# A change to a kernel

A Trainium2 kernel in raw Bass. Each change is traced through the code before it is run; then its result is given, and at the end why.

## The inputs

From the reference program:

~~~python
kernel_name = 'mk_gnn_resnorm_d1_gnn_r8_0c96a6'
_drawn_inputs = setup_inputs
def setup_inputs(seed: int=0):
    np.random.seed(seed)
    _w = jnp.asarray
    def _rec_inputs():
        import jax
        import jax.numpy as jnp
        _gk = jax.random.key(seed)
        x = -0.0006008 + 1.001 * jax.random.normal(jax.random.fold_in(_gk, 1), (6250, 128), jnp.float32)
        src = jax.random.randint(jax.random.fold_in(_gk, 2), (200000,), 0, 6250, jnp.int32)
        dst = jax.random.randint(jax.random.fold_in(_gk, 3), (200000,), 0, 6250, jnp.int32)
        _o = jnp.argsort(dst, stable=True)
        src = src[_o]
        dst = dst[_o]
        edge_type_65 = jax.random.randint(jax.random.fold_in(_gk, 12), (200000,), 0, 65, jnp.int32)
        return (x, src, dst, edge_type_65)
    x, src, dst, edge_type_65 = _rec_inputs()
    def _L0_gnn_setup():
        import jax, jax.numpy as jnp
        import numpy as np
        EPS = 1e-05
        key = jax.random.key(seed)
        ks = jax.random.split(key, 10)
        N, E, F_IN, F_OUT, R = (2500, 80000, 128, 128, 65)
        x = jax.random.normal(ks[0], (N, F_IN), dtype=jnp.float32)
        edge_index = jax.random.randint(ks[1], (2, E), 0, N, dtype=jnp.int64)
        edge_type = jax.random.randint(ks[2], (E,), 0, R, dtype=jnp.int64)
        s = 1.0 / np.sqrt(F_IN)
        W_rel = jax.random.normal(ks[3], (R, F_IN, F_OUT), dtype=jnp.float32) * s
        W_root = jax.random.normal(ks[4], (F_IN, F_OUT), dtype=jnp.float32) * s
        bias = jax.random.normal(ks[5], (F_OUT,), dtype=jnp.float32) * s
        W_res = jax.random.normal(ks[6], (F_IN, F_OUT), dtype=jnp.float32) * s
        b_res = jax.random.normal(ks[7], (F_OUT,), dtype=jnp.float32) * s
        gamma = jnp.ones((F_OUT,), dtype=jnp.float32)
        beta = jnp.zeros((F_OUT,), dtype=jnp.float32)
        return {'x': x, 'edge_index': edge_index, 'edge_type': edge_type, 'W_rel': W_rel, 'W_root': W_root, 'bias': bias, 'W_res': W_res, 'b_res': b_res, 'gamma': gamma, 'beta': beta}
    _L0_gnn_all = _L0_gnn_setup()
    _L0_gnn_in = {k: v for k, v in _L0_gnn_all.items() if k in ('W_rel', 'W_root', 'bias', 'W_res', 'b_res', 'gamma', 'beta')}
    del _L0_gnn_all
    return {'x': x, 'src': src, 'dst': dst, 'edge_type_65': edge_type_65, 'L0_gnn_W_rel': _L0_gnn_in['W_rel'], 'L0_gnn_W_root': _L0_gnn_in['W_root'], 'L0_gnn_bias': _L0_gnn_in['bias'], 'L0_gnn_W_res': _L0_gnn_in['W_res'], 'L0_gnn_b_res': _L0_gnn_in['b_res'], 'L0_gnn_gamma': _L0_gnn_in['gamma'], 'L0_gnn_beta': _L0_gnn_in['beta']}
def setup_inputs(seed=0):
    import zlib
    import numpy as np
    out = dict(_drawn_inputs(seed))
    spreads = {'L0_gnn_gamma': (1.0, 0.2), 'L0_gnn_beta': (0.0, 0.1)}
    factors = {}
    for name, (base, spread) in spreads.items():
        noise = np.random.default_rng([zlib.crc32(name.encode()), seed]).standard_normal(out[name].shape)
        drawn = base * np.exp(spread * noise) if base else spread * noise
        out[name] = jnp.asarray(drawn.astype(out[name].dtype))
    for name, factor in factors.items():
        out[name] = (out[name] * factor).astype(out[name].dtype)
    return out
~~~

## The kernel

This version passes the check below. Parts that the changes do not touch are left out, as marked.

~~~python
from contextlib import ExitStack
import concourse.bass as bass
from concourse import mybir
import numpy as np
F32 = mybir.dt.float32
BF16 = mybir.dt.bfloat16
I32 = mybir.dt.int32
ALU = mybir.AluOpType
ACT = mybir.ActivationFunctionType
AX = mybir.AxisListType
P = 128
CH = 16
WIN = 80
GE = P * CH
RPM = 4
EPS = 1e-5
def ceil_div(a, b):
    return -(-a // b)
def gnn(nc, x, src, dst, et, w_rel, w_root, bias, w_res, b_res, gamma, beta, out):
    N, F = x.shape
    E = src.shape[0]
    R = w_rel.shape[0]
    assert F == P and w_rel.shape[1] == P and w_rel.shape[2] == P
    NT = ceil_div(N, P)
    NLAST = N - (NT - 1) * P
    G = ceil_div(E, GE)
    ELAST = E - (G - 1) * GE
    PLAST = ELAST // CH
    assert ELAST % CH == 0 and G % 2 == 0 and NT % 2 == 1 and G == 2 * NT
    PASSES = ceil_div(N, WIN)
    NPIECE = R // RPM
    assert R == NPIECE * RPM + 1 and NPIECE % 4 == 0
    HC = N + WIN
# ... lines 34 to 40 stand in the diff
    etpad = nc.dram_tensor("etpad", (G * GE,), BF16, kind="Internal").ap()
    ytab_tiles = ytab.rearrange("(t p r) f -> t p (r f)", p=P, r=R)
    etpad_rows = etpad.rearrange("(g e) -> g e", e=GE)
    with ExitStack() as ctx:
        def sb(name, shape, dt):
            return ctx.enter_context(nc.sbuf_tensor(name, shape, dt))
        def pb(name, shape, dt):
            return ctx.enter_context(nc.psum_tensor(name, shape, dt))
        def sem(name):
            return ctx.enter_context(nc.semaphore(name))
        wall = sb("wall", [P, R * F], F32)
        stage = sb("stage", [P, 2, R * F], F32)
        H = sb("H", [P, HC], F32)
        CT = sb("CT", [R, HC], F32)
        srcs = sb("srcs", [P, G * CH], I32)
        dsts = sb("dsts", [P, G * CH], I32)
        ets = sb("ets", [P, G * CH], I32)
        et16 = sb("et16", [P, G * CH], BF16)
        drow = sb("drow", [1, G], F32)
        basec = sb("basec", [P, G], F32)
# ... lines 61 to 67 stand in the diff
        cinv = sb("cinv", [R, 2, 3, WIN], BF16)
        xt_in = sb("xt_in", [P, 2, F], F32)
        xT = [sb(f"xT{s}", [P, P], F32) for s in range(2)]
        wroot = sb("wroot", [P, F], F32)
        wres = sb("wres", [P, F], F32)
        ident = sb("ident", [P, P], F32)
        ones = sb("ones", [P, P], F32)
        iota_n = sb("iota_n", [P, WIN], F32)
        iota_r = sb("iota_r", [P, R], F32)
        pidx = sb("pidx", [P, 1], F32)
# ... lines 78 to 103 stand in the diff
        et16_done = sem("et16_done")
        etpad_in_dram = sem("etpad_in_dram")
        base_row = sem("base_row")
        base_ps = sem("base_ps")
        bad_rdy = sem("bad_rdy")
        bad_ps = sem("bad_ps")
        flag_rdy = sem("flag_rdy")
        dve_step = sem("dve_step")
        x_in = [sem(f"x_in{s}") for s in range(2)]
        xT_ps = sem("xT_ps")
        xT_rdy = sem("xT_rdy")
        piece_ps = sem("piece_ps")
        piece_out = sem("piece_out")
        root_done = sem("root_done")
        root_out = sem("root_out")
        tab_out = [sem(f"tab_out{s}") for s in range(2)]
        oh_rdy = sem("oh_rdy")
        cnt_ps = sem("cnt_ps")
        cnt_add = sem("cnt_add")
        cnt_step = sem("cnt_step")
        etb_in = [sem(f"etb_in{s}") for s in range(2)]
        idx_rdy = sem("idx_rdy")
        prep_step = sem("prep_step")
# ... lines 127 to 130 left out
        sp_turn = sem("sp_turn")
        gathered = [sem(f"gathered{s}") for s in range(2)]
        msg_ps = sem("msg_ps")
        msg_add = sem("msg_add")
# ... lines 135 to 150 stand in the diff
            return v.rearrange("(p a) -> p a", a=1)
        def grp(t, g):
            return t[:, bass.ds(g * CH, CH)]
        def both_paths(eng, fast, general):
            eng.wait_ge(flag_rdy, 1)
            bad = eng.value_load(flag[0:1, 0:1], min_val=0, max_val=P)
# ... lines 157 to 160 left out
        def general_passes(eng, one_pass, before_pass):
            with eng.Fori(0, PASSES) as p:
                one_pass(p)
# ... lines 164 to 193 stand in the diff
                    sp.wait_ge(xT_ps, i + 1)
                    sp.sem_inc(sp_turn)
# ... lines 196 to 208 stand in the diff
                if not first:
                    sp.wait_ge(rel_rdy, p * G + g - 1)
                    sp.sem_inc(sp_turn)
                sp.dma_start(etb[:, s, :], etpad_rows[bass.ds(g, 1), :].to_broadcast([R, GE])).then_inc(etb_in[s], 16)
# ... lines 213 to 218 left out
            def general_after(p):
# ... lines 220 to 224 left out
            def load_res(b, s):
                if isinstance(b, int) and b == NB - 1:
                    sp.dma_start(xin[s][:, 0:BG - 1, :], rows(x, b, BG - 1)).then_inc(xr_in[s], 16)
                    sp.dma_start(xin[s][0:NLAST, BG - 1, :], x[(NT - 1) * P:N, :]).then_inc(xr_in[s], 16)
                else:
                    sp.dma_start(xin[s], rows(x, b, BG)).then_inc(xr_in[s], 16)
            sp.wait_ge(norm_rdy, 1)
            load_res(0, 0)
# ... lines 233 to 243 stand in the diff
            sp.wait_ge(o_out[(NB - 1) % 2], 16 * ((NB + 1) // 2 + 1))
            sp.wait_ge(o_out[NB % 2], 16 * (NB // 2))
        @block.gpsimd
        def _(pool):
            nc.gpsimd.memset(ets[:, (G - 1) * CH:G * CH], -1).then_inc(padded, 1)
# ... lines 249 to 259 left out
            nc.gpsimd.iota(pidx[:], [[1, 1]], base=0, channel_multiplier=1,
                           allow_small_or_imprecise_dtypes=True).then_inc(consts, 1)
            nc.gpsimd.iota(passb[:], [[WIN, PASSES]], base=0, channel_multiplier=0,
                           allow_small_or_imprecise_dtypes=True).then_inc(consts, 1)
            nc.gpsimd.memset(CT[:], 0.0).then_inc(consts, 1)
            nc.gpsimd.memset(H[:, NT * P:HC], 0.0).then_inc(consts, 1)
# ... lines 266 to 272 stand in the diff
                    pool.wait_ge(msg_ps, p * G + g - 1)
                pool.sem_inc(pool_turn)
                for k in range(CH):
# ... lines 276 to 284 left out
            def general_after(p):
                pool.wait_ge(msg_add, (p + 1) * G)
                pool.sem_inc(pool_turn)
# ... lines 288 to 317 stand in the diff
                                         start=True, stop=True)
# ... lines 319 to 358 stand in the diff
                for b in range(4):
                    if not first:
                        pe.wait_ge(wts_rdy, (p * G + g - 1) * CH + 4 * b + 4)
                    for k in range(4 * b, 4 * b + 4):
                        for part in range(3):
                            ins = nc.tensor.matmul(bank[b][:, (k - 4 * b) * WIN:(k - 4 * b + 1) * WIN],
                                                   rel[:, k, :], cinv[:, s, part, :],
                                                   start=(part == 0), stop=(part == 2))
                    ins.then_inc(look_ps, 1)
            def messages(p, g, s, first2):
                pe.wait_ge(gathered[s], (p * (G // 2) + (g - s) // 2 + 1) * 16 * CH if not isinstance(g, int)
                           else p * (G // 2) * 16 * CH + (g // 2 + 1) * 16 * CH)
                if not first2:
                    pe.wait_ge(msg_add, p * G + g - 1)
                for k in range(CH):
                    pe.wait_ge(wts_rdy, (p * G + g) * CH + k + 1)
# ... lines 375 to 414 stand in the diff
                                         ACT.Copy).then_inc(piece_out, 1)
                act.wait_ge(root_done, i + 1)
# ... lines 417 to 424 stand in the diff
                for s in range(2):
                    tile(2 * j + s, s, False)
            tile(NT - 1, 0, False)
# ... lines 428 to 495 stand in the diff
                return basec[:, bass.ds(g, 1)]
            def count_pass(p, base_of, col_of):
# ... lines 498 to 512 stand in the diff
                base = base_of(g)
                if not first2:
# ... lines 515 to 521 stand in the diff
                nc.vector.reciprocal(cf[:, 1, :], cf[:, 0, :]).then_inc(prep_step, 1)
                dve.wait_ge(prep_step, n + 3)
                nc.vector.tensor_copy(cinv[:, s, 0, :], cf[:, 1, :]).then_inc(prep_step, 1)
                dve.wait_ge(prep_step, n + 4)
                nc.vector.tensor_tensor(cf[:, 2, :], cf[:, 1, :], cinv[:, s, 0, :], ALU.subtract
# ... lines 527 to 539 left out
            def weigh(p, g, s):
                for k in range(CH):
                    if k % 4 == 0:
                        dve.wait_ge(look_ps, (p * G + g) * 4 + k // 4 + 1)
                    nc.vector.scalar_tensor_tensor(
                        out=wts[:, s, k, :], in0=iota_n[:], scalar=dloc2[:, s, k:k + 1],
                        in1=bank[k // 4][:, (k % 4) * WIN:(k % 4 + 1) * WIN],
                        op0=ALU.is_equal, op1=ALU.mult).then_inc(wts_rdy, 1)
            def add_messages(p, g, s, base, first):
                if not first:
                    dve.wait_ge(msg_add, p * G + g)
# ... lines 551 to 586 stand in the diff
            dve.wait_ge(dve_step, k0)
            nc.vector.bn_aggr(col(MV, 2), bst[:].rearrange("p c s -> p (c s)")).then_inc(dve_step, 1)
            dve.wait_ge(dve_step, k0 + 1)
            nc.vector.tensor_scalar(col(STD), col(MV + 1), EPS, None, ALU.add).then_inc(norm_rdy, 1)
            dve.wait_ge(std_rdy, 1)
            nc.vector.reciprocal(col(SCL), col(STD)).then_inc(dve_step, 1)
            dve.wait_ge(dve_step, k0 + 2)
            nc.vector.tensor_tensor(col(SCL), col(SCL), col(GAM), ALU.mult).then_inc(dve_step, 1)
            dve.wait_ge(dve_step, k0 + 3)
# ... lines 596 to 644 stand in the diff
    import numpy as _np
    import concourse.bacc as _bacc
    from concourse import mybir as _mybir
# ... lines 648 to 658 left out
~~~

## The check

Each version is built for the chip and then run in the instruction-level simulator with its race detector on. The run must end, and the outputs must be finite and agree with the reference within bounds. A version can fail by a data race, a semaphore race, a deadlock, NaN or inf, wrong values, a read of memory that it has not written, or a refusal by the build. The simulator fills memory that was never written with NaN and refuses most reads of bytes that still belong to an earlier tile.

## Change 1, to the kernel above

~~~diff
--- before.py
+++ after.py
@@ -34,7 +34,7 @@
     assert HC >= NT * P
     BG = 7
     NB = NT // BG
-    assert NB * BG == NT and NB >= 2
+    assert NB * BG == NT and NB > 3
     BNC = 250
     assert N % BNC == 0
     ytab = nc.dram_tensor("ytab", (NT * P * R, F), F32, kind="Internal").ap()
@@ -61,7 +61,9 @@
         passb = sb("passb", [P, PASSES], F32)
         dloc2 = sb("dloc2", [P, 2, CH], F32)
         idx = [sb(f"idx{s}", [P, CH], I32) for s in range(2)]
-        etb = sb("etb", [R, 2, GE], BF16)
+        onehot_n = [sb(f"onehot_n{s}", [P, CH, WIN], BF16) for s in range(2)]
+        onehot_r = [sb(f"onehot_r{s}", [P, CH, R], BF16) for s in range(2)]
+        dcnt = sb("dcnt", [P, 2, CH], F32)
         rel1h = sb("rel1h", [R, 2, GE], BF16)
         wts = sb("wts", [P, 2, CH, WIN], F32)
         cf = sb("cf", [R, 4, WIN], F32)
@@ -78,26 +80,24 @@
         cols = sb("cols", [P, 16], F32)
         flag = sb("flag", [1, 1], I32)
         bst = sb("bst", [P, N // BNC, 6], F32)
-        wts_flat = wts[:].rearrange("p s k w -> p (s k w)")
-        onehot_n = [wts_flat[:, s * CH * WIN:s * CH * WIN + CH * WIN // 2].bitcast(BF16)
-                    .rearrange("p (k w) -> p k w", w=WIN) for s in range(2)]
-        onehot_r = [wts_flat[:, s * CH * WIN + CH * WIN // 2:s * CH * WIN + CH * WIN // 2 + CH * R // 2].bitcast(BF16)
-                    .rearrange("p (k r) -> p k r", r=R) for s in range(2)]
+        etb = wall[0:R, 0:GE].bitcast(BF16).rearrange("r (s e) -> r s e", s=2)
         ys = [stage[:, s, 0:CH * F].rearrange("p (k f) -> p k f", f=F) for s in range(2)]
         xin = [stage[:, s, 2 * BG * F:3 * BG * F].rearrange("p (t f) -> p t f", f=F) for s in range(2)]
-        zo = [stage[:, s, 3 * BG * F:4 * BG * F].rearrange("p (t f) -> p t f", f=F) for s in range(2)]
         oo = [stage[:, s, 4 * BG * F:5 * BG * F].rearrange("p (t f) -> p t f", f=F) for s in range(2)]
-        lst = [stage[:, s, 6 * BG * F:6 * BG * F + BG * 6].rearrange("p (t c) -> p t c", c=6) for s in range(2)]
-        lmv = [stage[:, s, 6 * BG * F + 64:6 * BG * F + 64 + BG * 2].rearrange("p (t c) -> p t c", c=2)
-               for s in range(2)]
-        lrs = [stage[:, s, 6 * BG * F + 96:6 * BG * F + 96 + 3 * BG].rearrange("p (c t) -> p c t", c=3)
-               for s in range(2)]
-        B_BIAS, B_RES, GAM, BET, BSUM, MX, MN, BAD, MV, STD, SCL, SHF = 0, 1, 2, 3, 4, 5, 6, 7, 8, 10, 11, 12
+        NS = 3
+        lst = sb("lst", [P, NS, BG, 6], F32)
+        lmv = sb("lmv", [P, NS, BG, 2], F32)
+        lrs = sb("lrs", [P, NS, 4, BG], F32)
+        (B_BIAS, B_RES, GAM, BET, BSUM, BAD, MV, STD, SCL, SHF) = (0, 1, 2, 3, 4, 5, 6, 8, 9, 10)
+        LO, HI, TWO_ON, ONE_ON = 11, 12, 13, 14
         bank = [pb(f"bank{i}", [P, 512], F32) for i in range(4)]
         root_ps = pb("root_ps", [P, 512], F32)
         tr_ps = pb("tr_ps", [P, 512], F32)
         acc_ps = [pb(f"acc_ps{i}", [P, 512], F32) for i in range(2)]
-        loaded = {n: sem("loaded_" + n) for n in ("src", "dst", "et", "wrel", "small")}
+        cnt_acc = [tr_ps[0:R, 0:WIN], root_ps[0:R, 0:WIN]]
+        last_banks = [bank[0], bank[1], bank[2], bank[3], root_ps, tr_ps]
+        loaded = {n: sem("loaded_" + n) for n in ("src", "dst", "et", "wroot", "small")}
+        wrel_in = [sem(f"wrel_in{q}") for q in range(4)]
         padded = sem("padded")
         pads_in = sem("pads_in")
         consts = sem("consts")
@@ -135,16 +135,17 @@
         norm_rdy = sem("norm_rdy")
         std_rdy = sem("std_rdy")
         relu_rdy = sem("relu_rdy")
-        tr_done = sem("tr_done")
-        z_add = sem("z_add")
-        fin_step = sem("fin_step")
+        sum_ps = sem("sum_ps")
+        row_step = sem("row_step")
         lv_rdy = sem("lv_rdy")
         lstd_rdy = sem("lstd_rdy")
+        lnorm_rdy = sem("lnorm_rdy")
         o_rdy = sem("o_rdy")
         xr_in = [sem(f"xr_in{s}") for s in range(2)]
         o_out = [sem(f"o_out{s}") for s in range(2)]
         block = ctx.enter_context(nc.Block())
-        NC_SMALL = 7
+        def rows_ps(b, t):
+            return last_banks[2 * (b % NS) + t // 4][:, t % 4 * P:(t % 4 + 1) * P]
         def col(c, n=1):
             return cols[:, c:c + n]
         def colvec(v):
@@ -164,30 +165,38 @@
                 before_pass(p)
         @block.sync
         def _(sp):
-            for n, t, v in (("dst", dsts, dst), ("et", ets, et), ("src", srcs, src)):
+            def load_x(i, s):
+                sp.dma_start(xt_in[:, s, :], x[bass.ds(i * P, P), :]).then_inc(x_in[s], 16)
+            load_x(0, 0)
+            qc = NPIECE // 4 * RPM
+            for q in range(4):
+                lo, hi = q * qc, (q + 1) * qc if q < 3 else R
+                sp.dma_start(wall[:, lo * F:hi * F].rearrange("p (r f) -> p r f", f=F),
+                             w_rel[lo:hi, :, :].rearrange("r p f -> p r f")).then_inc(wrel_in[q], 16)
+            sp.dma_start(wroot[:], w_root).then_inc(loaded["wroot"], 16)
+            sp.dma_start(wres[:], w_res).then_inc(loaded["wroot"], 16)
+            for c, v in ((B_BIAS, bias), (B_RES, b_res), (GAM, gamma), (BET, beta)):
+                sp.dma_start(col(c), colvec(v)).then_inc(loaded["small"], 16)
+            load_x(1, 1)
+            for n, t, v in (("et", ets, et), ("dst", dsts, dst), ("src", srcs, src)):
                 full = v[0:(G - 1) * GE].rearrange("(g p k) -> p g k", p=P, k=CH)
                 sp.dma_start(t[:, 0:(G - 1) * CH].rearrange("p (g k) -> p g k", k=CH), full).then_inc(loaded[n], 16)
                 sp.wait_ge(padded, 2)
                 sp.dma_start(t[0:PLAST, (G - 1) * CH:G * CH],
                              v[(G - 1) * GE:E].rearrange("(p k) -> p k", k=CH)).then_inc(loaded[n], 16)
-            def load_x(i, s):
-                sp.dma_start(xt_in[:, s, :], x[bass.ds(i * P, P), :]).then_inc(x_in[s], 16)
-            load_x(0, 0)
-            sp.dma_start(wroot[:], w_root).then_inc(loaded["small"], 16)
-            sp.dma_start(wres[:], w_res).then_inc(loaded["small"], 16)
-            for c, v in ((B_BIAS, bias), (B_RES, b_res), (GAM, gamma), (BET, beta)):
-                sp.dma_start(col(c), colvec(v)).then_inc(loaded["small"], 16)
-            sp.dma_start(wall[:].rearrange("p (r f) -> p r f", f=F),
-                         w_rel.rearrange("r p f -> p r f")).then_inc(loaded["wrel"], 16)
             sp.wait_ge(et16_done, 1)
             sp.dma_start(etpad.rearrange("(g p k) -> p g k", p=P, k=CH),
                          et16[:].rearrange("p (g k) -> p g k", k=CH)).then_inc(etpad_in_dram, 16)
-            load_x(1, 1)
+            half = NPIECE // 2 * RPM * F
             def store_tile(i, s):
+                tile = ytab_tiles[bass.ds(i, 1), :, :].rearrange("t p c -> (t p) c")
+                sp.wait_ge(piece_out, i * NPIECE + NPIECE // 2)
+                sp.sem_inc(sp_turn)
+                sp.dma_start(tile[:, 0:half], stage[:, s, 0:half]).then_inc(tab_out[s], 16)
                 sp.wait_ge(piece_out, (i + 1) * NPIECE)
                 sp.wait_ge(root_out, i + 1)
                 sp.sem_inc(sp_turn)
-                sp.dma_start(ytab_tiles[bass.ds(i, 1), :, :].rearrange("t p c -> (t p) c"), stage[:, s, :]).then_inc(tab_out[s], 16)
+                sp.dma_start(tile[:, half:], stage[:, s, half:]).then_inc(tab_out[s], 16)
             with sp.Fori(0, (NT - 3) // 2) as j:
                 for s in range(2):
                     i = 2 * j + s
@@ -196,13 +205,13 @@
                     load_x(i + 2, s)
                     store_tile(i, s)
             for i in range(NT - 3, NT):
+                if i + 2 < NT:
+                    sp.wait_ge(xT_ps, i + 1)
                 if i + 2 < NT - 1:
-                    sp.wait_ge(xT_ps, i + 1)
                     load_x(i + 2, i % 2)
                 elif i + 2 == NT - 1:
-                    sp.wait_ge(xT_ps, i + 1)
                     sp.wait_ge(padded, 3)
-                    sp.dma_start(xt_in[0:NLAST, i % 2, :], x[i * P + 2 * P:N, :]).then_inc(x_in[i % 2], 16)
+                    sp.dma_start(xt_in[0:NLAST, i % 2, :], x[(NT - 1) * P:N, :]).then_inc(x_in[i % 2], 16)
                 store_tile(i, i % 2)
             sp.wait_ge(etpad_in_dram, 16)
             def load_etb(p, g, s, first):
@@ -233,11 +242,12 @@
             load_res(1, 1)
             for b in range(NB):
                 s = b % 2
+                if b + 2 < NB:
+                    sp.wait_ge(sum_ps, (b + 1) * BG)
+                    load_res(b + 2, s)
                 sp.wait_ge(o_rdy, b + 1)
                 if b < NB - 1:
                     sp.dma_start(rows(out, b, BG), oo[s]).then_inc(o_out[s], 16)
-                    if b + 2 < NB:
-                        load_res(b + 2, s)
                 else:
                     sp.dma_start(rows(out, b, BG - 1), oo[s][:, 0:BG - 1, :]).then_inc(o_out[s], 16)
                     sp.dma_start(out[(NT - 1) * P:N, :], oo[s][0:NLAST, BG - 1, :]).then_inc(o_out[s], 16)
@@ -266,7 +276,7 @@
             pool.wait_ge(xT_ps, NT - 2)
             nc.gpsimd.memset(xt_in[:, (NT - 1) % 2, :], 0.0).then_inc(padded, 1)
             for s in range(2):
-                pool.wait_ge(tab_out[s], 16 * ((NT + 1 - s) // 2))
+                pool.wait_ge(tab_out[s], 32 * ((NT + 1 - s) // 2))
             def gather(p, g, s, first):
                 pool.wait_ge(idx_rdy, p * G + g + 1)
                 if not first:
@@ -288,30 +298,31 @@
             both_paths(pool, lambda: gather_pass(0), lambda: general_passes(pool, gather_pass, general_after))
         @block.tensor
         def _(pe):
-            pe.wait_ge(base_row, 1)
-            pe.wait_ge(consts, 2)
-            nc.tensor.matmul(tr_ps[:, 256:256 + G], ones[0:1, :], drow[:], start=True, stop=True).then_inc(base_ps, 1)
-            pe.wait_ge(bad_rdy, 1)
-            nc.tensor.matmul(tr_ps[0:1, 384:385], col(BAD), ones[:, 0:1], start=True, stop=True).then_inc(bad_ps, 1)
-            pe.wait_ge(flag_rdy, 1)
+            def spread_bases():
+                pe.wait_ge(base_row, 1)
+                nc.tensor.matmul(acc_ps[0][:, 0:G], ones[0:1, :], drow[:], start=True, stop=True).then_inc(base_ps, 1)
+            def sum_bad():
+                pe.wait_ge(bad_rdy, 1)
+                nc.tensor.matmul(acc_ps[0][0:1, G:G + 1], col(BAD), ones[:, 0:1], start=True, stop=True).then_inc(bad_ps, 1)
             def transpose_x(i, s, first, last):
                 pe.wait_ge(x_in[s], 8 * (i - s) + 16)
                 if not first:
                     pe.wait_ge(xT_rdy, i)
                 nc.tensor.transpose(tr_ps[:, 0:P], xt_in[:, s, :], ident[:]).then_inc(xT_ps, 1)
-            def table_tile(i, s, first, last, count):
+            def table_tile(i, s, first, last):
                 if not last:
                     transpose_x(i + 1, 1 - s, False, False)
                 pe.wait_ge(xT_rdy, i + 1)
                 for q in range(NPIECE):
                     if not (first and q < 4):
                         pe.wait_ge(piece_out, i * NPIECE + q - 3)
+                    if first and q % 4 == 0:
+                        pe.wait_ge(wrel_in[q // 4], 16)
                     nc.tensor.matmul(bank[q % 4][:], xT[s][:], wall[:, q * 512:(q + 1) * 512],
                                      start=True, stop=True).then_inc(piece_ps, 1)
-                    if count and q in (5, 13):
-                        u = q // 8
-                        count_group(0, 2 * i + u, u, first and u == 0)
-                    if q == 7:
+                    if q == 13:
+                        if first:
+                            pe.wait_ge(loaded["wroot"], 32)
                         if not first:
                             pe.wait_ge(root_out, i)
                         nc.tensor.matmul(root_ps[:, P:2 * P], xT[s][:], wall[:, NPIECE * 512:],
@@ -319,40 +330,33 @@
                         nc.tensor.matmul(root_ps[:, 0:P], wroot[:], xT[s][:], start=True, stop=False)
                         nc.tensor.matmul(root_ps[:, 0:P], wres[:], xT[s][:], start=False,
                                          stop=True).then_inc(root_done, 1)
-            def count_group(p, g, s, first):
+            def count_group(p, g, s, first2):
                 pe.wait_ge(oh_rdy, p * G + g + 1)
-                if not first:
-                    pe.wait_ge(cnt_add, p * G + g)
+                if not first2:
+                    pe.wait_ge(cnt_add, p * G + g - 1)
                 for k in range(CH):
-                    ins = nc.tensor.matmul(acc_ps[0][0:R, 0:WIN], onehot_r[s][:, k, :], onehot_n[s][:, k, :],
+                    ins = nc.tensor.matmul(cnt_acc[s], onehot_r[s][:, k, :], onehot_n[s][:, k, :],
                                            start=(k == 0), stop=(k == CH - 1))
                 ins.then_inc(cnt_ps, 1)
-            pe.wait_ge(loaded["small"], 16 * (NC_SMALL - 1))
-            pe.wait_ge(loaded["wrel"], 16)
+            pe.wait_ge(consts, 2)
             transpose_x(0, 0, True, False)
-            def table_and_counts():
-                table_tile(0, 0, True, False, True)
-                with pe.Fori(0, (NT - 3) // 2) as j:
-                    for u in (1, 2):
-                        table_tile(2 * j + u, u % 2, False, False, True)
-                for i in (NT - 2, NT - 1):
-                    table_tile(i, i % 2, False, i == NT - 1, True)
+            table_tile(0, 0, True, False)
+            with pe.Fori(0, (NT - 3) // 2) as j:
+                for u in (1, 2):
+                    table_tile(2 * j + u, u % 2, False, False)
+            spread_bases()
+            table_tile(NT - 2, 1, False, False)
+            sum_bad()
+            table_tile(NT - 1, 0, False, True)
+            pe.wait_ge(piece_out, NT * NPIECE)
             def count_pass(p):
-                count_group(p, 0, 0, True)
-                with pe.Fori(0, (G - 2) // 2) as j:
-                    for u in (1, 2):
-                        count_group(p, 2 * j + u, u % 2, False)
-                count_group(p, G - 1, 1, False)
+                for g in range(2):
+                    count_group(p, g, g, True)
+                with pe.Fori(1, G // 2) as j:
+                    for s in range(2):
+                        count_group(p, 2 * j + s, s, False)
             def count_after(p):
                 pe.wait_ge(cnt_add, (p + 1) * G)
-            def table_then_counts():
-                table_tile(0, 0, True, False, False)
-                with pe.Fori(0, (NT - 3) // 2) as j:
-                    for u in (1, 2):
-                        table_tile(2 * j + u, u % 2, False, False, False)
-                for i in (NT - 2, NT - 1):
-                    table_tile(i, i % 2, False, i == NT - 1, False)
-                general_passes(pe, count_pass, count_after)
             def lookup(p, g, s, first):
                 pe.wait_ge(rel_rdy, p * G + g + 1)
                 rel = rel1h[:, s, :].rearrange("r (p k) -> r k p", k=CH)
@@ -375,40 +379,47 @@
                     ins = nc.tensor.matmul(acc_ps[s][:, 0:WIN], ys[s][:, k, :], wts[:, s, k, :],
                                            start=(k == 0), stop=(k == CH - 1))
                 ins.then_inc(msg_ps, 1)
-            def message_pass(p):
-                for g in range(2):
-                    lookup(p, g, g, g == 0)
-                    messages(p, g, g, True)
-                with pe.Fori(1, G // 2) as j:
-                    for s in range(2):
-                        lookup(p, 2 * j + s, s, False)
-                        messages(p, 2 * j + s, s, False)
+            def message_group(p, g, s, count):
+                lookup(p, g, s, isinstance(g, int) and g == 0)
+                if count:
+                    count_group(p, g + 3, 1 - s, False)
+                messages(p, g, s, isinstance(g, int) and g < 2)
+            def message_pass(p, count):
+                for g in range(3):
+                    message_group(p, g, g % 2, count)
+                with pe.Fori(0, (G - 6) // 2) as j:
+                    for u in (3, 4):
+                        message_group(p, 2 * j + u, u % 2, count)
+                for g in range(G - 3, G):
+                    message_group(p, g, g % 2, False)
             def general_after(p):
                 pe.wait_ge(msg_add, (p + 1) * G)
             def fast():
-                table_and_counts()
-                pe.wait_ge(piece_out, NT * NPIECE)
-                message_pass(0)
+                for g in range(3):
+                    count_group(0, g, g % 2, g < 2)
+                message_pass(0, True)
             def general():
-                table_then_counts()
-                pe.wait_ge(piece_out, NT * NPIECE)
-                general_passes(pe, message_pass, general_after)
+                general_passes(pe, count_pass, count_after)
+                general_passes(pe, lambda p: message_pass(p, False), general_after)
             both_paths(pe, fast, general)
             for b in range(NB):
                 pe.wait_ge(relu_rdy, b + 1)
+                pe.wait_ge(xr_in[b % 2], 16 * (b // 2 + 1) + (16 if b == NB - 1 else 0))
+                if b >= NS:
+                    pe.wait_ge(o_rdy, b - NS + 1)
                 for t in range(BG):
                     i = b * BG + t
-                    if i >= 4:
-                        pe.wait_ge(z_add, i - 3)
-                    nc.tensor.transpose(bank[i % 4][:, 0:P], H[:, i * P:(i + 1) * P],
-                                        ident[:]).then_inc(tr_done, 1)
+                    n = NLAST if i == NT - 1 else P
+                    nc.tensor.matmul(rows_ps(b, t)[0:n, :], H[:, i * P:i * P + n], ident[:], start=True, stop=False)
+                    nc.tensor.matmul(rows_ps(b, t)[0:n, :], ident[0:n, 0:n], xin[b % 2][0:n, t, :],
+                                     start=False, stop=True).then_inc(sum_ps, 1)
         @block.scalar
         def _(act):
             def tile(i, s, first2):
                 act.wait_ge(xT_ps, i + 1)
                 nc.scalar.activation(xT[s][:], tr_ps[:, 0:P], ACT.Copy).then_inc(xT_rdy, 1)
                 if not first2:
-                    act.wait_ge(tab_out[s], 8 * (i - s))
+                    act.wait_ge(tab_out[s], 16 * (i - s))
                 for q in range(NPIECE):
                     act.wait_ge(piece_ps, i * NPIECE + q + 1)
                     nc.scalar.activation(stage[:, s, q * 512:(q + 1) * 512], bank[q % 4][:],
@@ -417,8 +428,7 @@
                 nc.scalar.activation(H[:, bass.ds(i * P, P)], root_ps[:, 0:P], ACT.Identity, bias=col(BSUM))
                 nc.scalar.activation(stage[:, s, NPIECE * 512:], root_ps[:, P:2 * P],
                                      ACT.Copy).then_inc(root_out, 1)
-            act.wait_ge(base_ps, 1)
-            act.wait_ge(dve_step, 2)
+            act.wait_ge(dve_step, 1)
             tile(0, 0, True)
             tile(1, 1, True)
             with act.Fori(1, NT // 2) as j:
@@ -428,68 +438,98 @@
             act.wait_ge(norm_rdy, 1)
             nc.scalar.activation(col(STD), col(STD), ACT.Sqrt).then_inc(std_rdy, 1)
             act.wait_ge(norm_rdy, 2)
-            for b in range(NB):
+            def relu(b):
                 h = H[:, b * BG * P:(b + 1) * BG * P]
                 nc.scalar.activation(h, h, ACT.Relu, bias=col(SHF), scale=col(SCL)).then_inc(relu_rdy, 1)
+            def root_of(b):
+                act.wait_ge(lv_rdy, b + 1)
+                nc.scalar.activation(lrs[:, b % NS, 1, :], lrs[:, b % NS, 0, :], ACT.Sqrt).then_inc(lstd_rdy, 1)
+            def scale_rows(b):
+                act.wait_ge(lnorm_rdy, b + 1)
+                if b >= 2:
+                    act.wait_ge(o_out[b % 2], 16 * (b // 2))
+                for t in range(BG):
+                    n = NLAST if b * BG + t == NT - 1 else P
+                    ins = nc.scalar.activation(oo[b % 2][0:n, t, :], rows_ps(b, t)[0:n, :], ACT.Identity,
+                                               bias=lrs[0:n, b % NS, 3, t:t + 1], scale=lrs[0:n, b % NS, 2, t:t + 1])
+                ins.then_inc(o_rdy, 1)
+            relu(0)
+            relu(1)
+            for b in range(NB):
+                if b + 2 < NB:
+                    relu(b + 2)
+                root_of(b)
                 if b >= 1:
-                    act.wait_ge(lv_rdy, b)
-                    nc.scalar.activation(lrs[(b - 1) % 2][:, 1, :], lrs[(b - 1) % 2][:, 0, :],
-                                         ACT.Sqrt).then_inc(lstd_rdy, 1)
-            act.wait_ge(lv_rdy, NB)
-            nc.scalar.activation(lrs[(NB - 1) % 2][:, 1, :], lrs[(NB - 1) % 2][:, 0, :],
-                                 ACT.Sqrt).then_inc(lstd_rdy, 1)
+                    scale_rows(b - 1)
+            scale_rows(NB - 1)
         @block.vector
         def _(dve):
-            dve.wait_ge(loaded["small"], 16 * (NC_SMALL - 1))
+            dve.wait_ge(loaded["small"], 64)
             nc.vector.tensor_tensor(col(BSUM), col(B_BIAS), col(B_RES), ALU.add).then_inc(dve_step, 1)
+            dve.wait_ge(loaded["et"], 32)
+            nc.vector.tensor_copy(et16[:], ets[:]).then_inc(et16_done, 1)
             dve.wait_ge(loaded["dst"], 32)
+            dve.wait_ge(loaded["src"], 32)
             dve.wait_ge(pads_in, 16)
             nc.vector.tensor_copy(drow[:], dsts[0:1, :].rearrange("p (g k) -> p g k", k=CH)[:, :, 0]
                                   ).then_inc(base_row, 1)
             dve.wait_ge(base_ps, 1)
-            nc.vector.tensor_copy(basec[:], tr_ps[:, 256:256 + G]).then_inc(dve_step, 1)
+            nc.vector.tensor_copy(basec[:], acc_ps[0][:, 0:G]).then_inc(dve_step, 1)
             dve.wait_ge(dve_step, 2)
-            local = stage[:, 0, 0:G * CH].rearrange("p (g k) -> p g k", k=CH)
-            nc.vector.tensor_tensor(local, dsts[:].rearrange("p (g k) -> p g k", k=CH),
-                                    basec[:].rearrange("p (g a) -> p g a", a=1).to_broadcast([P, G, CH]),
+            scratch = wts[:].rearrange("p s k w -> p (s k w)")
+            d3 = dsts[:].rearrange("p (g k) -> p g k", k=CH)
+            local, ahead, rise = scratch[:, 0:G * CH], scratch[:, 0:(G - 2) * CH], scratch[:, 0:G - 1]
+            def bases_k(g0, n):
+                return basec[:, g0:g0 + n].rearrange("p (g a) -> p g a", a=1).to_broadcast([P, n, CH])
+            nc.vector.tensor_tensor(local.rearrange("p (g k) -> p g k", k=CH), d3, bases_k(0, G),
                                     ALU.subtract).then_inc(dve_step, 1)
             dve.wait_ge(dve_step, 3)
-            nc.vector.tensor_reduce(col(MX), stage[:, 0, 0:G * CH], AX.X, ALU.max).then_inc(dve_step, 1)
-            nc.vector.tensor_reduce(col(MN), stage[:, 0, 0:G * CH], AX.X, ALU.min).then_inc(dve_step, 1)
+            nc.vector.tensor_reduce(col(HI), local, AX.X, ALU.max).then_inc(dve_step, 1)
+            nc.vector.tensor_reduce(col(LO), local, AX.X, ALU.min).then_inc(dve_step, 1)
             dve.wait_ge(dve_step, 5)
-            nc.vector.tensor_scalar(col(MX), col(MX), float(WIN - 1), None, ALU.is_gt).then_inc(dve_step, 1)
+            nc.vector.tensor_tensor(ahead.rearrange("p (g k) -> p g k", k=CH), d3[:, 0:G - 2, :],
+                                    bases_k(2, G - 2), ALU.subtract).then_inc(dve_step, 1)
             dve.wait_ge(dve_step, 6)
-            nc.vector.scalar_tensor_tensor(out=col(BAD), in0=col(MN), scalar=0.0, in1=col(MX), op0=ALU.is_lt,
-                                           op1=ALU.max).then_inc(bad_rdy, 1)
+            nc.vector.tensor_reduce(col(TWO_ON), ahead, AX.X, ALU.max).then_inc(dve_step, 1)
+            dve.wait_ge(dve_step, 7)
+            nc.vector.tensor_tensor(rise, basec[:, 1:G], basec[:, 0:G - 1], ALU.subtract).then_inc(dve_step, 1)
+            dve.wait_ge(dve_step, 8)
+            nc.vector.tensor_reduce(col(ONE_ON), rise, AX.X, ALU.min).then_inc(dve_step, 1)
+            nc.vector.tensor_scalar(col(HI), col(HI), float(WIN - 1), None, ALU.is_gt).then_inc(dve_step, 1)
+            nc.vector.tensor_scalar(col(TWO_ON), col(TWO_ON), 0.0, None, ALU.is_ge).then_inc(dve_step, 1)
+            dve.wait_ge(dve_step, 11)
+            nc.vector.scalar_tensor_tensor(out=col(HI), in0=col(LO), scalar=0.0, in1=col(HI), op0=ALU.is_lt,
+                                           op1=ALU.max).then_inc(dve_step, 1)
+            nc.vector.scalar_tensor_tensor(out=col(TWO_ON), in0=col(ONE_ON), scalar=0.0, in1=col(TWO_ON),
+                                           op0=ALU.is_lt, op1=ALU.max).then_inc(dve_step, 1)
+            dve.wait_ge(dve_step, 13)
+            nc.vector.tensor_tensor(col(BAD), col(HI), col(TWO_ON), ALU.max).then_inc(bad_rdy, 1)
             dve.wait_ge(bad_ps, 1)
-            nc.vector.tensor_copy(flag[:], tr_ps[0:1, 384:385]).then_inc(flag_rdy, 1)
-            dve.wait_ge(loaded["et"], 32)
-            dve.wait_ge(loaded["src"], 32)
-            nc.vector.tensor_copy(et16[:], ets[:]).then_inc(et16_done, 1)
+            nc.vector.tensor_copy(flag[:], acc_ps[0][0:1, G:G + 1]).then_inc(flag_rdy, 1)
             dve.wait_ge(consts, 8)
             def bcast_k(t2, n):
                 return t2.rearrange("p (k a) -> p k a", a=1).to_broadcast([t2.shape[0], CH, n])
             def bcast_n(t2, n):
                 return t2.rearrange("p (a n) -> p a n", a=1).to_broadcast([t2.shape[0], CH, n])
-            def local_dst(g, slot, base_col):
-                return nc.vector.tensor_tensor(dloc2[:, slot, :], grp(dsts, g), base_col.to_broadcast([P, CH]),
+            def local_dst(out, g, base_col):
+                return nc.vector.tensor_tensor(out, grp(dsts, g), base_col.to_broadcast([P, CH]),
                                                ALU.subtract)
             def count_build(p, g, s, base_col, first2):
                 n = (p * G + g) * 2
                 if not first2:
                     dve.wait_ge(cnt_ps, p * G + g - 1)
-                local_dst(g, s, base_col).then_inc(cnt_step, 1)
-                nc.vector.tensor_tensor(onehot_r[s], bcast_n(iota_r[:], R), bcast_k(grp(ets, g), R),
+                local_dst(dcnt[:, s, :], g, base_col).then_inc(cnt_step, 1)
+                nc.vector.tensor_tensor(onehot_r[s][:], bcast_n(iota_r[:], R), bcast_k(grp(ets, g), R),
                                         ALU.is_equal).then_inc(cnt_step, 1)
                 dve.wait_ge(cnt_step, n + 2)
-                nc.vector.tensor_tensor(onehot_n[s], bcast_n(iota_n[:], WIN), bcast_k(dloc2[:, s, :], WIN),
+                nc.vector.tensor_tensor(onehot_n[s][:], bcast_n(iota_n[:], WIN), bcast_k(dcnt[:, s, :], WIN),
                                         ALU.is_equal).then_inc(oh_rdy, 1)
-            def count_sum(p, g, base, first):
+            def count_sum(p, g, s, base, first):
                 if not first:
                     dve.wait_ge(cnt_add, p * G + g)
                 dve.wait_ge(cnt_ps, p * G + g + 1)
                 w = CT[:, bass.ds(base, WIN)]
-                nc.vector.tensor_tensor(w, w, acc_ps[0][0:R, 0:WIN], ALU.add).then_inc(cnt_add, 1)
+                nc.vector.tensor_tensor(w, w, cnt_acc[s], ALU.add).then_inc(cnt_add, 1)
             def fast_base(g):
                 return dve.value_load(dsts[0:1, bass.ds(g * CH, 1)], min_val=0, max_val=N - 1)
             def fast_col(g):
@@ -498,15 +538,15 @@
                 count_build(p, 0, 0, col_of(0), True)
                 base = base_of(0)
                 count_build(p, 1, 1, col_of(1), True)
-                count_sum(p, 0, base, True)
+                count_sum(p, 0, 0, base, True)
                 with dve.Fori(0, (G - 2) // 2) as j:
                     for u in (1, 2):
                         g = 2 * j + u
                         base = base_of(g)
                         count_build(p, g + 1, (u + 1) % 2, col_of(g + 1), False)
-                        count_sum(p, g, base, False)
+                        count_sum(p, g, u % 2, base, False)
                 base = base_of(G - 1)
-                count_sum(p, G - 1, base, False)
+                count_sum(p, G - 1, 1, base, False)
             NPREP = 7
             def prepare(p, g, s, first2, base_of, col_of):
                 n = (p * G + g) * NPREP
@@ -515,7 +555,7 @@
                     dve.wait_ge(msg_ps, p * G + g - 1)
                 nc.vector.scalar_tensor_tensor(out=idx[s][:], in0=grp(srcs, g), scalar=float(R), in1=grp(ets, g),
                                                op0=ALU.mult, op1=ALU.add).then_inc(idx_rdy, 1)
-                local_dst(g, s, col_of(g)).then_inc(prep_step, 1)
+                local_dst(dloc2[:, s, :], g, col_of(g)).then_inc(prep_step, 1)
                 nc.vector.tensor_scalar(cf[:, 0, :], CT[:, bass.ds(base, WIN)], 1.0, None,
                                         ALU.max).then_inc(prep_step, 1)
                 dve.wait_ge(prep_step, n + 2)
@@ -551,36 +591,42 @@
                 dve.wait_ge(msg_ps, p * G + g + 1)
                 w = H[:, bass.ds(base, WIN)]
                 nc.vector.tensor_tensor(w, w, acc_ps[s][:, 0:WIN], ALU.add).then_inc(msg_add, 1)
-            def message_pass(p, base_of, col_of):
+            def message_group(p, g, s, base_of, col_of, count, prep):
+                first = isinstance(g, int) and g == 0
+                if count >= 1:
+                    count_sum(p, g + 2, s, base_of(g + 2), False)
+                if count >= 2:
+                    count_build(p, g + 3, 1 - s, col_of(g + 3), False)
+                if prep:
+                    prepare(p, g + 1, 1 - s, first, base_of, col_of)
+                base = base_of(g)
+                weigh(p, g, s)
+                add_messages(p, g, s, base, first)
+            def message_pass(p, base_of, col_of, count):
                 prepare(p, 0, 0, True, base_of, col_of)
-                prepare(p, 1, 1, True, base_of, col_of)
-                base = base_of(0)
-                weigh(p, 0, 0)
-                add_messages(p, 0, 0, base, True)
-                with dve.Fori(0, (G - 2) // 2) as j:
-                    for u in (1, 2):
-                        g = 2 * j + u
-                        prepare(p, g + 1, (u + 1) % 2, False, base_of, col_of)
-                        base = base_of(g)
-                        weigh(p, g, u % 2)
-                        add_messages(p, g, u % 2, base, False)
-                base = base_of(G - 1)
-                weigh(p, G - 1, 1)
-                add_messages(p, G - 1, 1, base, False)
+                for g in range(3):
+                    message_group(p, g, g % 2, base_of, col_of, 2 * count, True)
+                with dve.Fori(0, (G - 6) // 2) as j:
+                    for u in (3, 4):
+                        message_group(p, 2 * j + u, u % 2, base_of, col_of, 2 * count, True)
+                for g in range(G - 3, G):
+                    message_group(p, g, g % 2, base_of, col_of, count * (g + 2 < G), g + 1 < G)
             def fast():
-                count_pass(0, fast_base, fast_col)
-                dve.wait_ge(cnt_add, G)
+                for g in range(3):
+                    count_build(0, g, g % 2, fast_col(g), g < 2)
+                    if g >= 1:
+                        count_sum(0, g - 1, (g - 1) % 2, fast_base(g - 1), g == 1)
                 dve.wait_ge(root_out, NT)
-                message_pass(0, fast_base, fast_col)
+                message_pass(0, fast_base, fast_col, 1)
             def general():
                 def bases(p):
                     return lambda g: p * WIN, lambda g: passb[:, bass.ds(p, 1)]
                 general_passes(dve, lambda p: count_pass(p, *bases(p)), lambda p: dve.wait_ge(cnt_add, (p + 1) * G))
                 dve.wait_ge(root_out, NT)
-                general_passes(dve, lambda p: message_pass(p, *bases(p)), lambda p: dve.wait_ge(msg_add, (p + 1) * G))
+                general_passes(dve, lambda p: message_pass(p, *bases(p), 0), lambda p: dve.wait_ge(msg_add, (p + 1) * G))
             both_paths(dve, fast, general)
             dve.wait_ge(msg_add, G)
-            k0 = 6
+            k0 = 13
             for c in range(N // BNC):
                 nc.vector.bn_stats(bst[:, c, :], H[:, c * BNC:(c + 1) * BNC]).then_inc(dve_step, 1)
             k0 += N // BNC
@@ -596,49 +642,36 @@
             nc.vector.tensor_tensor(col(SHF), col(MV), col(SCL), ALU.mult).then_inc(dve_step, 1)
             dve.wait_ge(dve_step, k0 + 4)
             nc.vector.tensor_tensor(col(SHF), col(BET), col(SHF), ALU.subtract).then_inc(norm_rdy, 1)
-            def begin(b):
-                s = b % 2
-                dve.wait_ge(xr_in[s], 16 * (b // 2 + 1) + (16 if b == NB - 1 else 0))
-                for t in range(BG):
-                    i = b * BG + t
-                    n = NLAST if i == NT - 1 else P
-                    dve.wait_ge(tr_done, i + 1)
-                    nc.vector.tensor_tensor(zo[s][0:n, t, :], xin[s][0:n, t, :], bank[i % 4][0:n, 0:P],
-                                            ALU.add).then_inc(z_add, 1)
-                for t in range(BG):
-                    i = b * BG + t
-                    n = NLAST if i == NT - 1 else P
-                    dve.wait_ge(z_add, i + 1)
-                    nc.vector.bn_stats(lst[s][0:n, t, :], zo[s][0:n, t, :]).then_inc(fin_step, 1)
+            def row_stats(b):
+                s = b % NS
+                if b >= NS:
+                    dve.wait_ge(o_rdy, b - NS + 1)
                 for t in range(BG):
                     n = NLAST if b * BG + t == NT - 1 else P
-                    dve.wait_ge(fin_step, step[0] + t + 1)
-                    nc.vector.bn_aggr(lmv[s][0:n, t, :], lst[s][0:n, t, :]).then_inc(fin_step, 1)
-                step[0] += 2 * BG
-                dve.wait_ge(fin_step, step[0])
-                nc.vector.tensor_scalar(lrs[s][:, 0, :], lmv[s][:, :, 1], EPS, None, ALU.add).then_inc(lv_rdy, 1)
-            def end(b):
-                s = b % 2
-                dve.wait_ge(lstd_rdy, b + 1)
-                nc.vector.reciprocal(lrs[s][:, 2, :], lrs[s][:, 1, :]).then_inc(fin_step, 1)
-                step[0] += 1
-                dve.wait_ge(fin_step, step[0])
-                if b >= 2:
-                    dve.wait_ge(o_out[s], 16 * (b // 2))
+                    if t % 4 == 0:
+                        dve.wait_ge(sum_ps, b * BG + min(t + 4, BG))
+                    nc.vector.bn_stats(lst[0:n, s, t, :], rows_ps(b, t)[0:n, :]).then_inc(row_step, 1)
                 for t in range(BG):
                     n = NLAST if b * BG + t == NT - 1 else P
-                    ins = nc.vector.tensor_scalar(oo[s][0:n, t, :], zo[s][0:n, t, :], lmv[s][0:n, t, 0:1],
-                                                  lrs[s][0:n, 2, t:t + 1], ALU.subtract, ALU.mult)
-                ins.then_inc(o_rdy, 1)
+                    dve.wait_ge(row_step, step[0] + t + 1)
+                    nc.vector.bn_aggr(lmv[0:n, s, t, :], lst[0:n, s, t, :]).then_inc(row_step, 1)
+                step[0] += 2 * BG
+                dve.wait_ge(row_step, step[0])
+                nc.vector.tensor_scalar(lrs[:, s, 0, :], lmv[:, s, :, 1], EPS, None, ALU.add).then_inc(lv_rdy, 1)
+            def row_scales(b):
+                s = b % NS
+                dve.wait_ge(lstd_rdy, b + 1)
+                nc.vector.reciprocal(lrs[:, s, 2, :], lrs[:, s, 1, :]).then_inc(row_step, 1)
+                step[0] += 1
+                dve.wait_ge(row_step, step[0])
+                nc.vector.scalar_tensor_tensor(out=lrs[:, s, 3, :], in0=lmv[:, s, :, 0], scalar=-1.0,
+                                               in1=lrs[:, s, 2, :], op0=ALU.mult, op1=ALU.mult).then_inc(lnorm_rdy, 1)
             step = [0]
-            nc.vector.memset(lmv[(NB - 1) % 2], 1.0).then_inc(fin_step, 1)
-            step[0] += 1
-            dve.wait_ge(fin_step, 1)
-            begin(0)
+            row_stats(0)
             for b in range(1, NB):
-                begin(b)
-                end(b - 1)
-            end(NB - 1)
+                row_stats(b)
+                row_scales(b - 1)
+            row_scales(NB - 1)
 _INS = ['x', 'src', 'dst', 'edge_type_65', 'L0_gnn_W_rel', 'L0_gnn_W_root', 'L0_gnn_bias', 'L0_gnn_W_res',
         'L0_gnn_b_res', 'L0_gnn_gamma', 'L0_gnn_beta']
 def kernel(**inputs):
~~~

### Trace

**1. Diff inventory, constants first.** N=6250, NT=49, NLAST=106, G=98, NPIECE=16, R=65, NB=7.
- Hunk 34: assert NB > 3.
- Hunk 61: `etb` buffer removed; `onehot_n`, `onehot_r`, `dcnt` added in SBUF.
- Hunk 78: `etb` aliases `wall`; `lst`, `lmv`, `lrs` become buffers with NS=3; columns renumbered; `cnt_acc` uses `tr_ps` and `root_ps`; `last_banks` has six banks; `wrel_in` added.
- Hunk 135: semaphores and `rows_ps`.
- SP hunks 164, 196, 233: load order, half stores on `tab_out`, residual loads after `sum_ps`.
- Pool 266: `tab_out` counts of 32 per tile.
- PE 288, 319, 375: bases and flag in `acc_ps[0]`, counts after the table, row sums by matmul.
- ACT 375 to 428: `tab_out` waits, row scaling.
- DVE 428 to 596: `et16` early, scratch in `wts`, counts merged into messages, row statistics.

**2. Space.** Bytes per partition: wall 33280, stage 66560, H and CT 50640, three index arrays 18816, et16 3136, drow/basec/passb 1100, dloc2 and idx 256, one-hots and dcnt 9408, rel1h 8192, wts 10240, cf and cinv 2240, xt_in and xT 2048, wroot/wres/ident/ones 2048, iotas and pidx 584, cols/flag/bst 668, lst/lmv/lrs 1008. The total is 210224. The Trainium skill's SBUF page gives about 208 KiB usable, so about 2,600 bytes remain. It fits.

**3. Is `etb` over `wall` safe?** The view is 2048 fp32, which is 2x2048 BF16. SP loads it only after `store_tile(48)` waited for `piece_out` 784 and `root_out` 49. Both follow the last reads of `wall` by PE. Closed.

**4. Start loads.** Quarter q covers relations 16q to 16q+15, the last up to 64. PE waits `wrel_in[q // 4]` at q=0,4,8,12, and reads relation 64 at q==13. `loaded["wroot"]` gets 32 and `loaded["small"]` gets 64, as waited. `x_in[0]` reaches 400 for tile 48, which is 25 loads. Which constants `consts` 2 covers stands in omitted lines.

**5. Half stores.** Each tile adds 32 to `tab_out[s]`. ACT for tile 2 waits `16 * (2 - 0)` = 32, exactly the two stores of tile 0. No later store on that semaphore has been issued then. Pool waits 800 and 768, for 25 and 24 tiles. Closed.

**6. Base and flag.** `spread_bases` writes `acc_ps[0]`, DVE copies after `base_ps`, and `sum_bad` follows `bad_rdy`. Messages come after `flag_rdy`. DVE steps run: BSUM 1, basec 2, local 3, HI and LO 4 and 5, ahead 6, TWO_ON 7, rise 8, then 9 to 11, then 12 and 13. `k0 = 13` agrees. Scratch needs 1568 of 2560 floats. `base_row` does not depend on PE, and the table tiles before `spread_bases` need from DVE only `dve_step` 1 and `et16_done`, both ahead of its `base_ps` wait, so the late `spread_bases` creates no cycle.

**7. Are the banks of `cnt_acc` free when counts begin?** Slot 0 is `tr_ps`. Its last reader is ACT's copy for tile 48, which increments `xT_rdy` to 49, and `table_tile(48)` waits for that. Slot 0 closes.

Slot 1 is `root_ps[0:R, 0:WIN]`. PE's tile 48 writes `root_ps` at q==13, then issues pieces 14 and 15. ACT's tile 48 runs pieces 0 to 15, bringing `piece_out` to 784, and only then runs
`act.wait_ge(root_done, i + 1)`, `activation(H[...], root_ps[:, 0:P], ...)`, `activation(stage[...], root_ps[:, P:2 * P], ...)`, with `root_out` going to 49 on the second.

PE after the table runs `pe.wait_ge(piece_out, NT * NPIECE)`, which is 784, reached before both of these reads. Next comes `flag_rdy`; its `sum_bad` was issued before tile 48, so it orders nothing about tile 48. `count_group(0, 0)` waits `oh_rdy` 1, and `count_group(0, 1)` waits `oh_rdy` 2.

**8. Does `oh_rdy` bring `root_out` 49 with it?** In DVE's `fast()`, `count_build` 0 and 1 need `flag_rdy`, `consts` 8 and `cnt_step`. `dve.wait_ge(root_out, NT)` comes after the g loop. The `first2` argument skips PE's wait on `cnt_add`. PE's last wait on `root_out` is in `table_tile(48)` and asks for 48, the previous tile. Hence PE's start=True matmul into `root_ps[0:65, 0:80]` and ACT's reads of `root_ps` for tile 48 are unordered. They overlap in bytes and in bank and quadrants. The Trainium skill's PSUM page states that a TensorE write against a ScalarE read in one bank and quadrant is a collision. The general path has the same gap: `count_pass` also starts group 1 with no wait on `root_out`.

**9. Is CT ordered inside DVE?** The old `dve.wait_ge(cnt_add, G)` is gone. In `fast()`, `count_sum` for group 1 writes CT from about node 64 to 143. Then come the `root_out` wait, `idx`, `local_dst`, and the `tensor_scalar` read of CT 0 to 79. No wait asks for `cnt_add` 2, so about 16 columns are an unawaited read after write. The same occurs at g=95: `count_sum` for 97, no build, then `prepare` for 96, whose `msg_ps` wait concerns PE group 94. In middle trips, `count_build` waits on a `cnt_step` raised by a later DVE instruction. The Trainium skill's VectorE page says the DRAIN does not make a same-engine read safe, though it also measures that one intervening op removes the stale read. This is therefore a second, weaker order fault, with numbers likely right.

**10. Count logic.** `prepare(g+1)` follows sums through g+2. A node of group g+1 also found in group g+3 is excluded by `TWO_ON`, and decreasing bases by `ONE_ON`. With about 64 nodes per group, the fast path is taken. Values hold.

**11. Tail.** Batch b uses banks 2(b%3) and 2(b%3)+1. PE at b=3 waits `o_rdy` 1. DVE waits for a whole bank's sums before reading: `sum_ps` 4, then 7 in batch 0. ACT reads batch b after `lnorm_rdy`, past DVE's statistics. ACT's order `root_of(3)`, `scale_rows(2)` meets DVE's `row_stats(3)`, `row_scales(2)` without a cycle. For b=6, partitions 106 to 127 of slot 0 hold values from batches 0 and 3, so the dropped memset leaves nothing unwritten. `xr_in[0]` and `o_out[0]` both reach 80. The last matmul has K=106 on both operands. Closed.

**12. Weighing.** No build refusal, cycle or wrong count was found. The strongest fault is `root_ps`: `count_group(0, 1)` on PE against ACT's final two reads, with `piece_out` 784 reached too early and `root_out` 49 awaited by neither PE nor the DVE builds that feed it. The missing order exists on every schedule, whatever the timing. The CT read in `prepare(0)` is a second candidate of the same class. The forecast is a data race.

Verdict before the run: it fails with a data race (chance of passing: 8 in 100).

### Result

The version failed with a data race.

~~~text
PsumBankConflict: PSUM bank conflict (core 0): PE WRITE(root_ps) and the earlier Activation READ(root_ps) both use PSUM bank 4, partitions 0-31, and nothing orders them: the earlier instruction is Activation instruction #931 and engine PE is only synchronized with Activation instructions through #929.
Prior Instruction I-3636 : ACT Activation out=[dt.float32@stage_set+8192:[[16640, 128], [1, 128]]] in=[dt.float32@root_ps_set+128:[[512, 128], [1, 128]], 0, 1, 0] func=ActivationFunctionType.Copy  update:S[root_out]++1
Current Instruction I-1110 :  PE Matmult wait:S[oh_rdy]>=2 out=[dt.float32@root_ps_set:[[512, 65], [1, 80]]] in=[dt.bfloat16@onehot_n1_set:[[1280, 128], [1, 80]], dt.bfloat16@onehot_r1_set:[[1040, 128], [1, 65]]] start_tensor_calc=True stop_tensor_calc=False tile_size=(128, 128) tile_position=(0, 0) 
~~~

## Trying a fix

Steps 7 and 8 found this: Activation #931 is the second `root_ps` read of tile 48, beyond PE's #929, and `oh_rdy` 2 brings no `root_out` 49. One wait before both paths supplies it. Step 9's unawaited `CT` reads need `cnt_add` waits.

~~~diff
--- before.py
+++ after.py
@@ -350,4 +350,5 @@
             table_tile(NT - 1, 0, False, True)
             pe.wait_ge(piece_out, NT * NPIECE)
+            pe.wait_ge(root_out, NT)
             def count_pass(p):
                 for g in range(2):
@@ -598,4 +599,6 @@
                 if count >= 2:
                     count_build(p, g + 3, 1 - s, col_of(g + 3), False)
+                if count >= 1:
+                    dve.wait_ge(cnt_add, p * G + g + 3)
                 if prep:
                     prepare(p, g + 1, 1 - s, first, base_of, col_of)
@@ -617,4 +620,5 @@
                     if g >= 1:
                         count_sum(0, g - 1, (g - 1) % 2, fast_base(g - 1), g == 1)
+                dve.wait_ge(cnt_add, 2)
                 dve.wait_ge(root_out, NT)
                 message_pass(0, fast_base, fast_col, 1)
~~~

`root_out` 49 follows both ACT reads and needs nothing from PE's counts, so it adds no cycle. DVE has issued two sums before `cnt_add` 2, and g + 3 sums before each later wait, up to 98 at g=95. No space is added. The remaining risk is a fault behind the first one, in the merged message loop, the left-out lines or the rewritten tail; the printed counts there agree. Chance of passing: 82 in 100.

The patched version passed the check.

The pass confirms that the patched version orders the reported pair; it was not run on a chip. `pe.wait_ge(root_out, NT)` cures the fault. It gives up overlap of group 0's count, which uses `tr_ps`, with ACT's last two reads; a wait before group 1 alone would keep it. No run tested the `cnt_add` waits alone, so their need is not proven; they could also stand in `prepare`, just before its `CT` read.

## Why change 1 failed

The rule comes from the message and the Trainium skill's PSUM page: a TensorE write and a ScalarE read in one bank and quadrant need ordering, even where their bytes differ. Before the change the counts went to `acc_ps[0]`, which ACT's table reads never touch. On a chip an overlap raises `PSUM_COLLISION` and can corrupt the read. No run shows whether the two would meet in time.

The trace in hindsight. The forecast of a data race was right, and steps 7 and 8 found its cause. One phrase in step 8 is false for the reported pair: "They overlap in bytes" holds for the Identity read, columns 0 to 127, but the Copy reads 128 to 255 against the matmul's 0 to 79. The pair conflicts by bank and quadrant.

No message reports the second candidate, step 9's unawaited `CT` read. The patched version waits there for `cnt_add`: 2 before `prepare` of group 0, and 98 before that of group 96. It does so in the middle trips too, where step 9 already found a wait on a later DVE instruction. Step 10's "the fast path is taken" rests on an estimate of the data and on left-out pad lines. Step 4 left `consts` 2 open because its lines are left out.

To carry over. When an accumulator moves to a PSUM bank and quadrant that another engine still drains, find that engine's last read there and check that the new writer is ordered after it, by a wait of its own or through another engine's waits; a neighbouring count such as `piece_out` may be complete earlier.
